# A change to a kernel

A Trainium2 kernel in raw Bass. Each change is traced through the code before it is run; then its result is given, and at the end why.

## The inputs

From the reference program:

~~~python
kernel_name = 'mk_adj_preln_d2_adj_512_a20f2c'
_drawn_inputs = setup_inputs
def setup_inputs(seed: int = 0):
    np.random.seed(seed)
    _w = jnp.asarray
    def _rec_inputs():
        import jax
        import jax.numpy as jnp
        _gk = jax.random.key(seed)
        x = -0.0002928 + 1 * jax.random.normal(jax.random.fold_in(_gk, 1), (4096, 512), jnp.float32)
        _a = jax.random.bernoulli(jax.random.fold_in(_gk, 2), 0.00390625, (4096, 4096))
        _a = jnp.logical_or(_a, jnp.swapaxes(_a, -1, -2))
        _a = jnp.logical_or(_a, jnp.eye(4096, dtype=bool))
        _af = _a.astype(jnp.float32)
        _af = _af * jax.random.uniform(jax.random.fold_in(_gk, 3), (4096, 4096), jnp.float32, 0.05, 1)
        adj = _af
        return x, adj
    x, adj = _rec_inputs()
    def _L0_gnn_setup():
        import jax, jax.numpy as jnp
        import numpy as np
        N = 8192
        D = 512
        key = jax.random.key(seed)
        k_h, k_a, k_q, k_k, k_v = jax.random.split(key, 5)
        H = jax.random.normal(k_h, (N, D), dtype=jnp.float32)
        A = jax.random.uniform(k_a, (N, N), dtype=jnp.float32)
        W_Q = jax.random.uniform(k_q, (D, D), dtype=jnp.float32)
        W_K = jax.random.uniform(k_k, (D, D), dtype=jnp.float32)
        W_V = jax.random.uniform(k_v, (D, D), dtype=jnp.float32)
        return {'H': H, 'A': A, 'W_Q': W_Q, 'W_K': W_K, 'W_V': W_V}
    _L0_gnn_all = _L0_gnn_setup()
    _L0_gnn_in = {k: v for k, v in _L0_gnn_all.items() if k in ('W_Q', 'W_K', 'W_V', )}
    del _L0_gnn_all
    def _L1_gnn_setup():
        import jax, jax.numpy as jnp
        import numpy as np
        N, DIN, F, H = (4096, 512, 64, 8)
        EPS = float(np.finfo(np.float64).eps)
        key = jax.random.key(seed)
        ks = jax.random.split(key, 6)
        scale_k = (6.0 / (DIN + F)) ** 0.5
        scale_a = (6.0 / (F + 1)) ** 0.5
        return {'x': jax.random.normal(ks[0], (N, DIN), jnp.float32), 'adj': jax.random.normal(ks[1], (N, N), jnp.float32), 'kernels': jax.random.uniform(ks[2], (H, DIN, F), jnp.float32, -scale_k, scale_k), 'attn_self': jax.random.uniform(ks[3], (H, F), jnp.float32, -scale_a, scale_a), 'attn_neigh': jax.random.uniform(ks[4], (H, F), jnp.float32, -scale_a, scale_a), 'biases': jnp.zeros((H, F), jnp.float32)}
    _L1_gnn_all = _L1_gnn_setup()
    _L1_gnn_in = {k: v for k, v in _L1_gnn_all.items() if k in ('kernels', 'attn_self', 'attn_neigh', 'biases', )}
    del _L1_gnn_all
    return {
        "x": x,
        "adj": adj,
        "L0_gnn_W_Q": _L0_gnn_in["W_Q"],
        "L0_gnn_W_K": _L0_gnn_in["W_K"],
        "L0_gnn_W_V": _L0_gnn_in["W_V"],
        "L1_gnn_kernels": _L1_gnn_in["kernels"],
        "L1_gnn_attn_self": _L1_gnn_in["attn_self"],
        "L1_gnn_attn_neigh": _L1_gnn_in["attn_neigh"],
        "L1_gnn_biases": _L1_gnn_in["biases"],
    }
def setup_inputs(seed=0):
    import zlib
    import numpy as np
    out = dict(_drawn_inputs(seed))
    spreads = {'L1_gnn_biases': (0.0, 0.8)}
    factors = {'L0_gnn_W_Q': 8.0,
     'L0_gnn_W_K': 7.871,
     'L1_gnn_kernels': 8.0,
     'L1_gnn_attn_self': 8.0,
     'L1_gnn_attn_neigh': 8.0}
    for name, (base, spread) in spreads.items():
        noise = np.random.default_rng([zlib.crc32(name.encode()), seed]).standard_normal(out[name].shape)
        drawn = base * np.exp(spread * noise) if base else spread * noise
        out[name] = jnp.asarray(drawn.astype(out[name].dtype))
    for name, factor in factors.items():
        out[name] = (out[name] * factor).astype(out[name].dtype)
    return out
~~~

## The kernel

This version passes the check below. Parts that the changes do not touch are left out, as marked.

~~~python
from contextlib import ExitStack
import numpy as np
import concourse.bass as bass
from concourse import mybir
ALU = mybir.AluOpType
ACT = mybir.ActivationFunctionType
AX = mybir.AxisListType
F32 = mybir.dt.float32
F16 = mybir.dt.float16
P = 128
N, D = 4096, 512
HEADS, F = 8, 64
BLOCKS = N // P
DT = D // P
CHUNK = 512
CHUNKS = N // CHUNK
TPC = CHUNK // P
LN_EPS = 1e-5
SUM_EPS = float(np.finfo(np.float64).eps)
P_SCALE = 2.0 ** 15
G_TOP = 1024.0
LEAST = 1e-30
M_TOP = 1024.0
W_TOP = 64.0
GROUPS = 2
GH = HEADS // GROUPS
PIECE_ROWS = 32
ROWS_USED = 18
NEAR_ONES, FAR_ONES = (1, 4, 6, 10, 15), (0, 3, 5, 9, 14)
# ... lines 30 to 36 stand in the diff
        self.number = 2 * pair + offset
        self.parity = offset % 2
        self.pair = pair + offset // 2
def ge(eng, sem, value):
    if isinstance(value, int) and value <= 0:
        return
    eng.wait_ge(sem, value)
def hold(eng, held):
    eng.sem_inc(held, 1)
def pipeline(eng, step, lag):
    def static(j):
        step(lambda k: RowBlock(j // 2, j % 2 - k) if 0 <= j - k < BLOCKS else None)
    for j in range(4):
        static(j)
    with eng.Fori(2, BLOCKS // 2) as pair:
        for offset in range(2):
            step(lambda k: RowBlock(pair, offset - k))
    for j in range(BLOCKS, BLOCKS + lag):
        static(j)
def open_allocator(nc, stack, prefix):
    def sb(name, shape, dt=F32):
        return stack.enter_context(nc.sbuf_tensor(prefix + name, shape, dt))
    def ps(name, shape=(P, CHUNK)):
        return stack.enter_context(nc.psum_tensor(prefix + name, list(shape), F32))
    def sem(name):
        return stack.enter_context(nc.semaphore(prefix + name))
    return sb, ps, sem
def make_identity(nc, ident):
    with nc.semaphore("ident_zeroed") as zeroed, nc.semaphore("ident_done") as done, nc.Block() as block:
        @block.gpsimd
        def _(pool):
            pool.memset(ident[:, :], 0.0).then_inc(zeroed, 1)
            pool.wait_ge(zeroed, 1)
            pool.affine_select(out=ident[:, :], in_=ident[:, :], compare_op=ALU.not_equal, fill=1.0,
                               base=0, pattern=[[-1, P]], channel_multiplier=1).then_inc(done, 1)
            pool.wait_ge(done, 1)
def prepare_weights(nc, ident, wqT, wkT, wv, wvT, m_parts, v_parts, m_unit, v_unit):
    with ExitStack() as stack:
        sb, ps, sem = open_allocator(nc, stack, "m_")
        wq_sb = sb("wq", [P, DT, D])
        wk_sb = sb("wk", [P, DT, D])
        wvT_sb = sb("wvT", [P, DT, D])
        wv_sb = sb("wv", [P, DT, D])
        m_sb = sb("m", [P, DT, D])
        m_top = sb("m_top", [P, 1])
        m_diagonal = sb("m_diagonal", [P, P])
        m_inverse = sb("m_inverse", [P, 1])
        top = sb("top", [P, DT])
        unit = sb("unit", [P, DT])
        diagonal = sb("diagonal", [P, DT, P])
        ones = sb("ones", [P, P])
        scale = sb("scale", [P, D])
        psM, psW, psTop = [ps("psM0"), ps("psM1")], ps("psW"), ps("psTop")
        m_step, m_spread, parts_step = sem("m_step"), sem("m_spread"), sem("parts_step")
        loaded, product, copied = sem("loaded"), sem("product"), sem("copied")
# ... lines 92 to 106 left out
        def _(pe):
            pe.wait_ge(loaded, 32)
            for rows in range(DT):
                ge(pe, copied, rows - 1)
                for t in range(DT):
                    mm = pe.matmul(psM[rows % 2][:, :], wq_sb[:, t, rows * P:(rows + 1) * P], wk_sb[:, t, :],
                                   start=(t == 0), stop=(t == DT - 1))
                mm.then_inc(product, 1)
            pe.wait_ge(ones_ready, 1)
            pe.wait_ge(diagonal_ready, DT)
            for t in range(DT):
                mm = pe.matmul(psW[:, t * P:(t + 1) * P], ones[:, :], diagonal[:, t, :], start=True, stop=True)
            mm.then_inc(spread, 1)
# ... lines 120 to 122 left out
        def _(act):
            for rows in range(DT):
                act.wait_ge(product, rows + 1)
                act.activation(m_sb[:, rows, :], psM[rows % 2][:, :], ACT.Copy).then_inc(copied, 1)
# ... lines 127 to 171 left out
def project_rows(nc, ident, rows, weights, res):
    with ExitStack() as stack:
        sb, ps, sem = open_allocator(nc, stack, "q_")
# ... lines 175 to 210 left out
        x_rows = rows.rearrange("(b p) d -> b p d", p=P)
        @block.sync
        def _(sp):
            def step(at):
                b = at(0)
                ge(sp, h_ready, b.number - 1)
                sp.dma_start(xin[:, b.parity, :], x_rows[b.number]).then_inc(x_loaded[b.parity], 16)
            pipeline(sp, step, 0)
        @block.scalar
        def _(act):
            def step(at):
# ... lines 222 to 225 left out
                if a:
# ... lines 227 to 229 left out
                    act.activation(hT[:, a.parity, 0, :], psT[a.parity][:, :], ACT.Copy).then_inc(hT_high, 1)
                if z:
                    act.wait_ge(v_ready, z.number + 1)
                    hold(act, held_v)
                    act.activation(res["v_hi"][:, z.number, :], psV[z.parity][:, :], ACT.Copy).then_inc(v_high, 1)
                if b:
                    act.wait_ge(norm_ready, b.number + 1)
                    ge(act, hT_ready, b.number - 1)
                    act.activation(h[:, b.parity, :], xin[:, b.parity, :], ACT.Relu,
                                   bias=shift[:, b.parity:b.parity + 1],
                                   scale=rstd[:, b.parity:b.parity + 1]).then_inc(h_ready, 1)
                if z:
                    act.wait_ge(gT_ready, z.number + 1)
                    ge(act, stored[z.parity], 16 * z.pair)
                    act.activation(gT[:, z.parity, 0, :], psG[:, :], ACT.Copy).then_inc(gT_high, 1)
            pipeline(act, step, 2)
        @block.tensor
        def _(pe):
            def product(ps, row, parts, ready):
                passes = ((0, 0), (0, 1), (1, 0))
                for i, (h_part, w_part) in enumerate(passes):
# ... lines 251 to 254 left out
                    for t in range(DT):
                        mm = pe.matmul(ps[row.parity][:, :], hT[:, row.parity, h_part, t * P:(t + 1) * P],
                                       parts[:, w_part, t, :], start=(i == 0 and t == 0),
                                       stop=(i == len(passes) - 1 and t == DT - 1))
                mm.then_inc(ready, 1)
            def step(at):
                a, z = at(1), at(2)
                if a:
                    pe.wait_ge(h_ready, a.number + 1)
                    ge(pe, hT_low, a.number - 1)
                    for t in range(DT):
                        mm = pe.transpose(psT[a.parity][:, t * P:(t + 1) * P], h[:, a.parity, t * P:(t + 1) * P],
                                          ident[:, :])
                    mm.then_inc(hT_ready, 1)
                if z:
# ... lines 270 to 273 left out
                    for t in range(DT):
                        mm = pe.transpose(psG[:, t * P:(t + 1) * P], gs[:, t * P:(t + 1) * P], ident[:, :])
                    mm.then_inc(gT_ready, 1)
# ... lines 277 to 281 left out
        def _(pool):
            def step(at):
                a, z = at(1), at(2)
                if a:
                    for part, (ready, kept) in enumerate(((hT_high, "hT_hi"), (hT_low, "hT_lo"))):
                        pool.wait_ge(ready, a.number + 1)
                        pool.tensor_copy(res[kept][:, :, a.number, :],
                                         hT[:, a.parity, part, :].rearrange("p (t q) -> p t q", t=DT)
                                         ).then_inc(hT_kept, 1)
                if z:
# ... lines 292 to 294 left out
                    pool.dma_start(res["g_dram"][z.number], gT[:, z.parity, :, :]).then_inc(stored[z.parity], 16)
# ... lines 296 to 301 left out
        def _(dve):
            SMALL = 6
            def variance(b):
                n = b.number
                dve.wait_ge(x_loaded[b.parity], 16 * (b.pair + 1))
                dve.bn_stats(stats[:, :], xin[:, b.parity, :]).then_inc(dve_stat, 1)
# ... lines 308 to 311 left out
                dve.tensor_scalar(var[:, :], mv[:, 1:2], LN_EPS, None, ALU.add).then_inc(var_ready, 1)
            def norm(b):
# ... lines 314 to 320 left out
                dve.tensor_scalar(corr[:, :], vrr[:, :], -0.5, 1.5, ALU.mult, ALU.add).then_inc(dve_stat, 1)
                dve.wait_ge(dve_stat, SMALL * n + 5)
                dve.tensor_tensor(rstd[:, b.parity:b.parity + 1], r0[:, :], corr[:, :], ALU.mult).then_inc(dve_stat, 1)
                dve.wait_ge(dve_stat, SMALL * n + 6)
                dve.scalar_tensor_tensor(out=shift[:, b.parity:b.parity + 1], in0=mv[:, 0:1], scalar=-1.0,
                                         in1=rstd[:, b.parity:b.parity + 1],
                                         op0=ALU.mult, op1=ALU.mult).then_inc(norm_ready, 1)
            def scale_g(z):
# ... lines 329 to 331 left out
                dve.tensor_reduce(gtop[:, :], psY[z.parity][:, :], AX.X, ALU.max,
# ... lines 333 to 341 left out
                dve.tensor_scalar(gs[:, :], psY[z.parity][:, :], ginv[:, :], None, ALU.mult).then_inc(gs_ready, 1)
            def split_hT(a):
                dve.wait_ge(hT_high, a.number + 1)
                dve.tensor_tensor(hT[:, a.parity, 1, :], psT[a.parity][:, :], hT[:, a.parity, 0, :],
                                  ALU.subtract).then_inc(hT_low, 1)
            def split_v(z):
                dve.wait_ge(v_high, z.number + 1)
                dve.tensor_tensor(res["v_lo"][:, z.number, :], psV[z.parity][:, :], res["v_hi"][:, z.number, :],
                                  ALU.subtract).then_inc(v_low, 1)
            def split_g(z):
                dve.wait_ge(gT_high, z.number + 1)
                dve.tensor_tensor(gT[:, z.parity, 1, :], psG[:, :], gT[:, z.parity, 0, :],
# ... lines 354 to 368 left out
def attend(nc, ident, res):
# ... lines 370 to 374 left out
    with ExitStack() as stack:
        sb, ps, sem = open_allocator(nc, stack, "a_")
# ... lines 377 to 417 left out
        def _(sp):
            def step(at):
                b, a = at(0), at(1)
                if b:
                    ge(sp, scores_ready, CHUNKS * (b.number - 1))
                    sp.dma_start(gT[:, b.parity, :, :], res["g_dram"][b.number]).then_inc(g_loaded[b.parity], 16)
                    for q in range(CHUNKS // 2):
                        ge(sp, scores_taken, CHUNKS * (b.number - 1) + 2 * q + 2)
                        cols = slice(2 * q * CHUNK, (2 * q + 2) * CHUNK)
                        sp.dma_start(adj[:, cols], adj_rows[b.number, :, cols]).then_inc(adj_loaded[q], 16)
                if a:
                    for q in range(TURNS):
                        cols = slice(q * TURN, (q + 1) * TURN)
# ... lines 431 to 439 left out
        def _(pool):
# ... lines 441 to 445 left out
            def store_flags(b, q):
# ... lines 447 to 453 left out
                pool.dma_start(mask_rows[q * STRIP // MC:(q + 1) * STRIP // MC, :, b.number, :
                                         ].rearrange("c p m -> p c m"),
                               flags[:, q % 2, :].rearrange("p (c m) -> p c m", m=MC)).then_inc(flags_stored[q % 2], 16)
# ... lines 457 to 476 left out
        def _(pe):
            def score(b, c):
                if c == 0:
                    pe.wait_ge(g_loaded[b.parity], 16 * (b.pair + 1))
                ge(pe, scores_taken, CHUNKS * b.number + c - 1)
                parts = [(g, t, hT) for t in range(DT) for g, hT in ((1, "hT_hi"), (0, "hT_lo"), (0, "hT_hi"))]
                for i, (g, t, hT) in enumerate(parts):
                    mm = pe.matmul(psS[c % 2][:, :], gT[:, b.parity, g, t * P:(t + 1) * P],
                                   res[hT][:, t, c * TPC:(c + 1) * TPC, :],
                                   start=(i == 0), stop=(i == len(parts) - 1))
                mm.then_inc(scores_ready, 1)
            def weighted_mean(a):
                ge(pe, mean_ready, a.number - 1)
                for k in range(BLOCKS):
                    if k % (TURN // P) == 0:
                        pe.wait_ge(pT_loaded[k // (TURN // P)], 32 * (a.number + 1))
                    for i, (pT, v) in enumerate(((pT_lo, "v_hi"), (pT_hi, "v_lo"), (pT_hi, "v_hi"))):
                        mm = pe.matmul(psU[a.parity][:, :], pT[:, k * P:(k + 1) * P], res[v][:, k, :],
                                       start=(k == 0 and i == 0), stop=(k == BLOCKS - 1 and i == 2))
                    if k % (TURN // P) == TURN // P - 1:
                        mm.then_inc(pT_used, 1)
# ... lines 498 to 506 left out
        def _(act):
            def step(at):
                b = at(0)
                if b:
                    act.wait_ge(neg_ready, b.number + 1)
                    act.activation(scores[:, :], scores[:, :], ACT.Exp, bias=neg_max[:, b.parity:b.parity + 1],
                                   accum_out=sums[:, b.parity:b.parity + 1]).then_inc(exp_ready, 1)
                    act.wait_ge(exp_ready, b.number + 1)
                    for q in range(TURNS):
                        cols = slice(q * TURN, (q + 1) * TURN)
# ... lines 517 to 520 left out
        def _(dve):
            def step(at):
                b, a = at(0), at(1)
                if b:
                    ge(dve, scores_taken, CHUNKS * (b.number - 1))
                    dve.tensor_copy(row_scale[:, b.parity:b.parity + 1], res["row_scale"][:, bass.ds(b.number, 1)]
                                    ).then_inc(scale_ready, 1)
                    dve.wait_ge(scale_ready, b.number + 1)
                for c in range(CHUNKS):
                    cols = slice(c * CHUNK, (c + 1) * CHUNK)
                    if b:
# ... lines 532 to 538 left out
                        dve.tensor_tensor_reduce(out=scores[:, cols], in0=psS[c % 2][:, :], in1=adj[:, cols],
                                                 scale=row_scale[:, b.parity:b.parity + 1], scalar=-3.0e38,
                                                 op0=ALU.mult, op1=ALU.max, accum_out=maxes[:, c:c + 1]
                                                 ).then_inc(scores_taken, 1)
                if b:
                    dve.wait_ge(scores_taken, CHUNKS * (b.number + 1))
                    dve.tensor_reduce(neg_max[:, b.parity:b.parity + 1], maxes[:, :], AX.X, ALU.max,
                                      negate=True).then_inc(neg_ready, 1)
                    for q in range(TURNS):
                        cols = slice(q * TURN, (q + 1) * TURN)
# ... lines 549 to 552 left out
                if a:
                    dve.wait_ge(exp_ready, a.number + 1)
                    dve.reciprocal(recip[:, :], sums[:, a.parity:a.parity + 1]).then_inc(recip_ready, 1)
# ... lines 556 to 559 left out
                    dve.scalar_tensor_tensor(out=x1_out[:, :], in0=psU[a.parity][:, :], scalar=recip[:, :],
# ... lines 561 to 565 left out
                    dve.tensor_tensor(x1_out[:, :], x1_out[:, :], x_in[:, :], ALU.add).then_inc(x1_ready, 1)
# ... lines 567 to 576 left out
def graph_rows(nc, ident, st, terms, res):
    XS = 4
    with ExitStack() as stack:
        sb, ps, sem = open_allocator(nc, stack, "g_")
# ... lines 581 to 604 left out
        def _(sp):
            for b in range(BLOCKS):
# ... lines 607 to 611 left out
                if b == XS - 1:
                    for i, name in enumerate(("attn_self", "attn_neigh")):
# ... lines 614 to 643 left out
        def _(dve):
            dve.tensor_scalar(var[:, :], moments[:, :, 1], LN_EPS, None, ALU.add).then_inc(var_ready, 1)
# ... lines 646 to 652 left out
            dve.tensor_scalar(corr[:, :], vrr[:, :], -0.5, 1.5, ALU.mult, ALU.add).then_inc(norm_step, 1)
# ... lines 654 to 659 left out
            for b in range(BLOCKS + 1):
                if b < BLOCKS:
# ... lines 662 to 666 left out
                    dve.tensor_reduce(st[:, 0, :, b], prod_self[:, :].rearrange("p (h f) -> p h f", h=HEADS),
                                      AX.X, ALU.add).then_inc(s_ready, 1)
                if b:
                    dve.wait_ge(neigh_ready, b)
                    dve.tensor_reduce(st[:, 1, :, b - 1],
                                      prod_neigh[:, (b - 1) % 2, :].rearrange("p (h f) -> p h f", h=HEADS),
                                      AX.X, ALU.add).then_inc(t_ready, 1)
# ... lines 674 to 676 left out
        def _(pe):
            def turn(b):
# ... lines 679 to 681 left out
                for t in range(DT):
                    mm = pe.transpose(psT[b % 2][:, t * P:(t + 1) * P], h[:, b % 2, t * P:(t + 1) * P], ident[:, :])
                mm.then_inc(hT_ready, 1)
            turn(0)
            pe.wait_ge(w_loaded, 16)
            for b in range(BLOCKS):
                if b + 1 < BLOCKS:
                    turn(b + 1)
# ... lines 690 to 692 left out
                for t in range(DT):
                    mm = pe.matmul(psY[b % 2][:, :], hT[:, b % 2, t * P:(t + 1) * P], wk1[:, t, :],
                                   start=(t == 0), stop=(t == DT - 1))
                mm.then_inc(y_ready, 1)
        @block.gpsimd
        def _(pool):
            pool.wait_ge(norm_step, 6)
            pool.memset(terms[:, :, :, ROWS_USED:PIECE_ROWS, :], 0.0).then_inc(filled, 1)
            for side, at in enumerate((NEAR_ONES, FAR_ONES)):
# ... lines 702 to 711 left out
def distance_terms(nc, ident, st, terms, res):
# ... lines 713 to 717 left out
    with ExitStack() as stack:
        sb, ps, sem = open_allocator(nc, stack, "d_")
# ... lines 720 to 739 left out
        psX = [stack.enter_context(nc.psum_tensor(f"d_psX{i}", [P, SPAN * P], F16)) for i in range(4)]
# ... lines 741 to 748 left out
        def rows(side, first, count=1, step=1):
# ... lines 750 to 766 left out
        def _(sp):
            for i in range(MASK_SLOTS):
                sp.dma_start(res["mask_tile"][:, i, :, :],
                             res["mask_dram"][0, :, i * MASK_BLOCKS:(i + 1) * MASK_BLOCKS, :]
                             ).then_inc(res["mask_loaded"][i], 16)
        @block.vector
        def _(dve):
# ... lines 774 to 797 left out
            dve.tensor_tensor(both[:, :, :], u[:, :, :], u_half[:, :, :], ALU.add).then_inc(piece, 1)
# ... lines 799 to 812 left out
            dve.tensor_tensor(rows(S, 3)[:, :, 0, :], by_head(square, S), by_head(square_half, S), ALU.subtract
                              ).then_inc(near_written, 1)
            dve.tensor_tensor(rows(S, 14)[:, :, 0, :], by_head(rest_two, S), by_head(rest_two_half, S), ALU.subtract
                              ).then_inc(near_written, 1)
            dve.tensor_tensor(rows(T, 4)[:, :, 0, :], by_head(square, T), by_head(square_half, T), ALU.subtract
                              ).then_inc(far_written, 1)
            dve.tensor_tensor(rows(T, 15)[:, :, 0, :], by_head(rest_two, T), by_head(rest_two_half, T), ALU.subtract
                              ).then_inc(far_written, 1)
            dve.tensor_scalar(rows(T, 2, 2, 6), spread_over(u_half, T, 2), -2.0, None, ALU.mult).then_inc(far_written, 1)
            dve.tensor_scalar(rows(T, 12)[:, :, 0, :], by_head(u_half, T), -2.0 * DOWN, None, ALU.mult
                              ).then_inc(far_written, 1)
            dve.tensor_scalar(rows(T, 7, 2, 6), spread_over(low_half, T, 2), -2.0, None, ALU.mult
                              ).then_inc(far_written, 1)
            dve.tensor_scalar(rows(T, 17)[:, :, 0, :], by_head(low_half, T), -2.0 * DOWN, None, ALU.mult
                              ).then_inc(far_written, 1)
            dve.tensor_scalar(rows(T, 11, 2, 5), spread_over(low_rest, T, 2), -2.0 * UP, None, ALU.mult
                              ).then_inc(far_written, 1)
            dve.tensor_copy(rows(T, 1)[:, :, 0, :], by_head(square_half, T)).then_inc(far_written, 1)
            dve.tensor_copy(rows(T, 6)[:, :, 0, :], by_head(rest_half, T)).then_inc(far_written, 1)
            dve.tensor_copy(rows(T, 10)[:, :, 0, :], by_head(rest_two_half, T)).then_inc(far_written, 1)
            for i in range(0, 4 * ROUNDS, 2):
                keep(dve.tensor_copy, dve, i, kept[0])
        @block.scalar
        def _(act):
            act.wait_ge(ones_ready, 1)
            act.activation(warm[:, :], ones[:, 0:1], ACT.Exp).then_inc(warmed, 1)
            act.wait_ge(piece, 8)
            act.activation(rows(S, 2, 2, 5), spread_over(u_half, S, 2), ACT.Copy).then_inc(near_written, 1)
            act.activation(rows(S, 11)[:, :, 0, :], by_head(u_half, S), ACT.Copy, scale=DOWN).then_inc(near_written, 1)
            act.activation(rows(S, 8, 2, 5), spread_over(low_half, S, 2), ACT.Copy).then_inc(near_written, 1)
            act.activation(rows(S, 16)[:, :, 0, :], by_head(low_half, S), ACT.Copy, scale=DOWN).then_inc(near_written, 1)
            act.activation(rows(S, 0)[:, :, 0, :], by_head(square_half, S), ACT.Copy).then_inc(near_written, 1)
            act.wait_ge(piece, 11)
            act.activation(rows(S, 12, 2, 5), spread_over(low_rest, S, 2), ACT.Copy, scale=UP).then_inc(near_written, 1)
            act.activation(rows(S, 5)[:, :, 0, :], by_head(rest_half, S), ACT.Copy).then_inc(near_written, 1)
            act.wait_ge(piece, 13)
            act.activation(rows(S, 9)[:, :, 0, :], by_head(rest_two_half, S), ACT.Copy).then_inc(near_written, 1)
            for i in range(1, 4 * ROUNDS, 2):
                keep(lambda out, in_: act.activation(out, in_, ACT.Copy), act, i, kept[1])
        @block.tensor
        def _(pe):
            pe.wait_ge(ones_ready, 1)
            pe.wait_ge(top_step, 2)
            pe.matmul(psTop[:, 0:P], ones[:, :], diagonal[:, :], start=True, stop=True).then_inc(spread, 1)
            pe.wait_ge(piece, 1)
            for i in range(4 * ROUNDS):
                side, group, part = place(i)
                if i == 0:
                    pe.wait_ge(near_written, NEAR_WRITES - 1)
                if i == 2 * ROUNDS:
                    pe.wait_ge(far_written, FAR_WRITES - 1)
                if i >= 4:
                    pe.wait_ge(kept[i % 2], (i - 4) // 2 + 1)
                for j in range(SPAN):
                    mm = pe.transpose(psX[i % 4][:, j * P:(j + 1) * P],
                                      terms[:, side, group * GH:(group + 1) * GH, :, part * SPAN + j
                                            ].rearrange("p a r -> p (a r)"), ident_half[:, :])
                mm.then_inc(turned, 1)
def aggregate(nc, ident, res):
    MT = MC // P
    HALF = MC // 2
    PAIRS = GH // 2
    PARTS = GROUPS * (N // MC)
    STEPS = PARTS * BLOCKS
    WS = 8
# ... lines 878 to 888 stand in the diff
        mask_tile, mask_loaded, mask_dram = res["mask_tile"], res["mask_loaded"], res["mask_dram"]
# ... lines 890 to 896 stand in the diff
        sumsT = sb("sumsT", [P, HALF])
        y = sb("y", [P, MT, GH * F])
        x1 = sb("x1", [P, MT, GH * F])
        recip = sb("recip", [P, MT, GH])
        psD = ps("psD", (P, GH * MC))
        psO = [ps(f"psO{i}") for i in range(PAIRS)]
        psR, psN = ps("psR"), ps("psN")
        const_ready, bias_loaded = sem("const_ready"), sem("bias_loaded")
# ... lines 905 to 912 stand in the diff
        near, far, feats = res["near"], res["far"], res["feats"]
        x1_view = res["x1_dram"].rearrange("(c t p) (g d) -> c g p t d", t=MT, p=P, g=GROUPS)
        y_view = res["out"].rearrange("(c t p) (g d) -> c g p t d", t=MT, p=P, g=GROUPS)
        def at(g):
            o, k = divmod(g, BLOCKS)
# ... lines 918 to 945 stand in the diff
        @block.sync
        def _(sp):
            for i in range(MASK_SLOTS, STEPS // MASK_BLOCKS):
                chunk, _, k = at(MASK_BLOCKS * i)
                sp.wait_ge(masked, MASK_BLOCKS * (i - MASK_SLOTS + 1))
                sp.dma_start(mask_tile[:, i % MASK_SLOTS, :, :], mask_dram[chunk, :, k:k + MASK_BLOCKS, :]
                             ).then_inc(mask_loaded[i % MASK_SLOTS], 16)
        @block.gpsimd
        def _(pool):
            pool.memset(pick[:, :, :], 0.0).then_inc(const_ready, 1)
            pool.wait_ge(const_ready, 1)
            pool.memset(pick[:, :, :].rearrange("p a r -> p (a r)")[:, 0::33], 1.0).then_inc(const_ready, 1)
            pool.dma_start(bias[:, :], res["biases"].partition_broadcast(P)).then_inc(bias_loaded, 16)
            def add(g):
                q, k = divmod(g, BLOCKS)
# ... lines 961 to 985 stand in the diff
            pool.wait_ge(y_stored, 16 * PARTS)
        @block.scalar
        def _(act):
            def weigh(g):
# ... lines 990 to 998 stand in the diff
                               ACT.Exp, scale=res["neg_unit"][:, :]).then_inc(exped, 1)
            def copy_out(q):
                if q:
                    act.wait_ge(nat_ready, MT * q)
# ... lines 1003 to 1016 stand in the diff
                slot, i = g % WS, g // MASK_BLOCKS
                dve.wait_ge(mask_loaded[i % MASK_SLOTS], 16 * (i // MASK_SLOTS + 1))
                dve.wait_ge(exped, g + 1)
                dve.scalar_tensor_tensor(out=w[:, slot, :, :],
                                         in0=mask_tile[:, i % MASK_SLOTS, g % MASK_BLOCKS, :
                                                       ].unsqueeze(1).broadcast_to([P, GH, MC]),
                                         scalar=0.0, in1=w[:, slot, :, :], op0=ALU.is_gt, op1=ALU.mult
                                         ).then_inc(masked, 1)
            def add(g):
                q, k = divmod(g, BLOCKS)
                total = dve_partial[:, :]
# ... lines 1028 to 1034 stand in the diff
                dve.wait_ge(dve_added, dve_adds(g) - 1)
                dve.tensor_tensor(total, total, w[:, g % WS, DVE_HEAD, :], ALU.add).then_inc(dve_added, 1)
            def divide(q, t):
                dve.wait_ge(nat_ready, MT * q + t + 1)
                sums = psN[:, PAIRS * P:PAIRS * P + GH]
                dve.tensor_scalar(recip[:, t, :], sums, SUM_EPS, None, ALU.add).then_inc(eps_added, 1)
                dve.wait_ge(eps_added, MT * q + t + 1)
                dve.reciprocal(recip[:, t, :], recip[:, t, :]).then_inc(recip_ready, 1)
                dve.wait_ge(recip_ready, MT * q + t + 1)
                if q:
                    dve.wait_ge(y_stored, 16 * q)
                dve.tensor_tensor(y[:, t, :].rearrange("p (a f) -> p a f", a=GH),
                                  psN[:, 0:PAIRS * P].rearrange("p (a f) -> p a f", a=GH),
                                  recip[:, t, :].unsqueeze(2).broadcast_to([P, GH, F]), ALU.mult
                                  ).then_inc(divided, 1)
            def add_bias(q):
                if q == 0:
                    dve.wait_ge(bias_loaded, 16)
                dve.wait_ge(divided, MT * (q + 1))
                group = q % GROUPS
                columns = bias[:, group * GH * F:(group + 1) * GH * F]
                dve.tensor_tensor(y[:, :, :], y[:, :, :], columns.unsqueeze(1).broadcast_to([P, MT, GH * F]), ALU.add
                                  ).then_inc(biased, 1)
            def add_x1(q):
                dve.wait_ge(x1_loaded, 16 * (q + 1))
                dve.wait_ge(biased, q + 1)
                dve.scalar_tensor_tensor(out=y[:, :, :], in0=y[:, :, :], scalar=0.0, in1=x1[:, :, :],
                                         op0=ALU.max, op1=ALU.add).then_inc(y_ready, 1)
            for half in range(2):
                dve.tensor_reduce(back[:, half, :],
                                  ident[:, :].rearrange("p (u h r) -> p h r u", u=2, h=2)[:, half, 0:GH, :],
                                  AX.X, ALU.add).then_inc(back_ready, 1)
# ... lines 1067 to 1073 stand in the diff
                t, off = divmod(k - TURN_AT - 1, TURN_EVERY)
                if off == 0 and 0 <= t < MT:
                    divide(q, t)
                if k == ADD_AT:
# ... lines 1078 to 1083 stand in the diff
            add_x1(PARTS - 1)
        @block.tensor
        def _(pe):
            def distances(g):
                chunk, group, k = at(g)
                if g:
                    pe.wait_ge(exped, g)
                for a in range(GH):
                    rows = slice(32 * a, 32 * a + ROWS_USED)
                    mm = pe.matmul(psD[:, a * MC:(a + 1) * MC], far[rows, group, k * P:(k + 1) * P],
                                   near[rows, group, chunk * MC:(chunk + 1) * MC], start=True, stop=True)
                mm.then_inc(dist_ready, 1)
            def gather(g):
                chunk, group, k = at(g)
                q, slot = g // BLOCKS, g % WS
                pe.wait_ge(masked, g + 1)
                for pair in range(PAIRS):
                    if k == 0 and q:
                        pe.wait_ge(outT_copied, (PAIRS + 1) * (q - 1) + pair + 1)
                    for i in range(2):
                        head = group * GH + 2 * pair + i
                        mm = pe.matmul(psO[pair][F * i:F * i + F, :], feats[:, k, F * head:F * head + F],
# ... lines 1106 to 1130 stand in the diff
                if MT * q + t:
                    pe.wait_ge(divided, MT * q + t)
                for i in range(PAIRS):
                    pe.transpose(psN[:, i * P:(i + 1) * P], outT[:, i, t * P:(t + 1) * P], ident[:, :])
                half, column = divmod(t * P, HALF)
                pe.matmul(psN[:, PAIRS * P:PAIRS * P + GH], sumsT[:, column:column + P], back[:, half, :],
                          start=True, stop=True).then_inc(nat_ready, 1)
            pe.wait_ge(const_ready, 2)
            pe.wait_ge(back_ready, 2)
            FIRST_SUMS = next(two for turn in sums_at for two in turn)
            for g in range(LEAD):
                distances(g)
            for g in range(STEPS):
                if g + LEAD < STEPS:
                    distances(g + LEAD)
                q, k = g // BLOCKS - 1, g % BLOCKS
                t, off = divmod(k - TURN_AT, TURN_EVERY)
# ... lines 1148 to 1153 stand in the diff
    g_dram = nc.dram_tensor("g_dram", [BLOCKS, P, 2, D], F16).ap()
    x1_dram = nc.dram_tensor("x1_dram", [N, D], F32).ap()
    mask_dram = nc.dram_tensor("mask_dram", [N // MC, P, BLOCKS, MC], I8).ap()
    with nc.sbuf_tensor("ident", [P, P], F32) as ident, nc.sbuf_tensor("moments", [P, 2 * BLOCKS], F32) as moments:
        make_identity(nc, ident)
        with ExitStack() as stack:
            def resident(name, shape, dt):
                return stack.enter_context(nc.sbuf_tensor(name, shape, dt))
            res = {"x": x, "adj": adj, "adjT": adjT, "mask_dram": mask_dram, "moments": moments, "g_dram": g_dram, "x1_dram": x1_dram,
                   "v_hi": resident("v_hi", [P, BLOCKS, D], F16), "v_lo": resident("v_lo", [P, BLOCKS, D], F16),
                   "v_unit": resident("v_unit", [P, D], F32),
                   "hT_hi": resident("hT_hi", [P, DT, BLOCKS, P], F16),
                   "hT_lo": resident("hT_lo", [P, DT, BLOCKS, P], F16),
                   "row_scale": resident("row_scales", [P, BLOCKS], F32)}
            with nc.sbuf_tensor("m_parts", [P, 2, DT, D], F16) as m_parts, \
                    nc.sbuf_tensor("v_parts", [P, 2, DT, D], F16) as v_parts, \
                    nc.sbuf_tensor("score_unit", [P, 1], F32) as m_unit, nc.semaphore("row_scale_ready") as ready:
                prepare_weights(nc, ident, wqT, wkT, wv, wvT, m_parts, v_parts, m_unit, res["v_unit"])
                project_rows(nc, ident, x, m_parts,
                             res | {"v_parts": v_parts, "m_unit": m_unit, "row_scale_ready": ready})
            attend(nc, ident, res)
        with ExitStack() as stack:
            def resident(name, shape, dt):
                return stack.enter_context(nc.sbuf_tensor(name, shape, dt))
            res = {"feats": resident("feats", [P, BLOCKS, HEADS * F], F32),
                   "near": resident("near", [P, GROUPS, N], F16), "far": resident("far", [P, GROUPS, N], F16),
                   "neg_unit": resident("neg_unit", [P, 1], F32),
                   "mask_tile": resident("mask_tile", [P, MASK_SLOTS, MASK_BLOCKS, MC], I8),
                   "mask_loaded": [stack.enter_context(nc.semaphore(f"mask_loaded{i}")) for i in range(MASK_SLOTS)],
                   "mask_dram": mask_dram,
                   "moments": moments, "x1_dram": x1_dram, "biases": biases, "out": out,
                   "w_dram": wk1, "attn_self": attn_self, "attn_neigh": attn_neigh}
            with nc.sbuf_tensor("st", [P, 2, HEADS, BLOCKS], F32) as st, \
                    nc.sbuf_tensor("terms", [P, 2, HEADS, PIECE_ROWS, BLOCKS], F16) as terms:
                graph_rows(nc, ident, st, terms, res)
                distance_terms(nc, ident, st, terms, res)
            aggregate(nc, ident, res)
def kernel(x, adj, L0_gnn_W_Q, L0_gnn_W_K, L0_gnn_W_V, L1_gnn_kernels, L1_gnn_attn_self, L1_gnn_attn_neigh,
           L1_gnn_biases):
    import concourse.bacc as bacc
    from concourse.bass_utils import run_bass_kernel_spmd
    def laid(a):
        return np.ascontiguousarray(np.asarray(a))
    arrays = {
        "x": laid(x), "adj": laid(adj), "adjT": laid(np.asarray(adj).T),
        "wqT": laid(np.asarray(L0_gnn_W_Q).T), "wkT": laid(np.asarray(L0_gnn_W_K).T),
        "wv": laid(L0_gnn_W_V), "wvT": laid(np.asarray(L0_gnn_W_V).T),
        "wk1": laid(np.asarray(L1_gnn_kernels).transpose(1, 0, 2).reshape(D, HEADS * F)),
        "attn_self": laid(L1_gnn_attn_self).reshape(-1), "attn_neigh": laid(L1_gnn_attn_neigh).reshape(-1),
        "biases": laid(L1_gnn_biases).reshape(-1),
    }
    nc = bacc.Bacc("TRN2", target_bir_lowering=False, num_devices=1)
    args = [nc.dram_tensor(name, a.shape, F32, kind="ExternalInput").ap() for name, a in arrays.items()]
    out = nc.dram_tensor("out", (N, D), F32, kind="ExternalOutput").ap()
# ... lines 1208 to 1210 left out
~~~

## The check

Each version is built for the chip and then run in the instruction-level simulator with its race detector on. The run must end, and the outputs must be finite and agree with the reference within bounds. A version can fail by a data race, a semaphore race, a deadlock, NaN or inf, wrong values, a read of memory that it has not written, or a refusal by the build. The simulator fills memory that was never written with NaN and refuses most reads of bytes that still belong to an earlier tile. The race detector takes semaphore waits and drains, with what follows from them, as order. Queue order serves between TensorE's matmuls and transposes, except in the row-tile case below; on another engine it does not order a compute instruction's write after an earlier compute instruction's read, whatever the distance. It also counts as data races, when nothing orders them, two engines on one PSUM bank and 32-partition quadrant, reads included; two matmuls from different row tiles of one tiling mode into one bank and quadrant; and two Pool instructions in which different Q7 cores both read or both write the same 16 partitions, the cores being counted from each operand's start partition. A wait on an engine's compute instruction covers its earlier compute instructions. Most reads of SBUF or PSUM bytes last written under another tensor's name are refused, padding included.

## Change 1, to the kernel above

~~~diff
--- before.py
+++ after.py
@@ -30,7 +30,7 @@
 UNIT_TOP = 64.0
 MC = CHUNK
 MASK_SLOTS = 2
-MASK_BLOCKS = 8
+MASK_BLOCKS = 4
 I8 = mybir.dt.int8
 class RowBlock:
     def __init__(self, pair, offset):
@@ -878,11 +878,10 @@
     LEAD = 3
     TURN_AT, TURN_EVERY = 4, 6
     DMA_HEADS = 2, 3
-    DMA_ENDS = BLOCKS - 4
     CHAINS = 3
     DVE_HEAD = 1
-    DVE_ENDS = BLOCKS - 2
     LINGER = 3
+    FLUSH_AT = 2
     ADD_AT = TURN_AT + TURN_EVERY * MT
     with ExitStack() as stack:
         sb, ps, sem = open_allocator(nc, stack, "w_")
@@ -890,7 +889,7 @@
         w = sb("w", [P, WS, GH, MC])
         pick = sb("pick", [P, GH, 32])
         back = sb("back", [P, 2, GH])
-        partial = sb("partial", [P, CHAINS, 2, MC])
+        partial = sb("partial", [P, 2, CHAINS, 2, MC])
         dve_partial = sb("dve_partial", [P, MC])
         bias = sb("bias", [P, HEADS * F])
         outT = sb("outT", [P, PAIRS, MC])
@@ -905,8 +904,8 @@
         dist_ready, exped, masked, w_used = sem("dist_ready"), sem("exped"), sem("masked"), sem("w_used")
         mixed, outT_copied = sem("mixed"), sem("outT_copied")
         back_ready = sem("back_ready")
-        dve_added = sem("dve_added")
-        dma_added = [sem(f"dma_added{i}") for i in range(CHAINS)]
+        dve_added, flushed = sem("dve_added"), sem("flushed")
+        dma_added = [[sem(f"dma_added{parity}{i}") for i in range(CHAINS)] for parity in range(2)]
         nat_ready, eps_added, recip_ready, divided = sem("nat_ready"), sem("eps_added"), sem("recip_ready"), sem("divided")
         biased, x1_loaded, y_ready, y_stored = sem("biased"), sem("x1_loaded"), sem("y_ready"), sem("y_stored")
         block = stack.enter_context(nc.Block())
@@ -918,28 +917,23 @@
             return o // GROUPS, o % GROUPS, k
         def dma_adds(g, chain):
             q, k = divmod(g, BLOCKS)
-            in_part = (DMA_ENDS - chain + CHAINS - 1) // CHAINS
-            return 16 * (in_part * q + (min(k, DMA_ENDS - 1) - chain + CHAINS) // CHAINS)
+            in_part = (BLOCKS - chain + CHAINS - 1) // CHAINS
+            return 16 * (in_part * (q // 2) + (k - chain + CHAINS) // CHAINS)
         def dve_adds(g):
             q, k = divmod(g, BLOCKS)
-            taken = min((k + 1) // 2, DVE_ENDS // 2)
-            return (DVE_ENDS // 2 - 1) * q + (max(taken - 1, 1) if taken else 0)
+            taken = (k + 1) // 2
+            return (BLOCKS // 2 - 1) * q + (max(taken - 1, 1) if taken else 0)
         def on_tensor(k):
-            return [a for a in range(GH) if not (k < DMA_ENDS and a in DMA_HEADS)
-                    and not (k < DVE_ENDS and k % 2 and a == DVE_HEAD)]
+            return [a for a in range(GH) if a not in DMA_HEADS and not (k % 2 and a == DVE_HEAD)]
         def sums_of_part():
             waiting, turns = [], []
             for k in range(BLOCKS):
                 waiting += [(k, a) for a in on_tensor(k)]
                 turns.append([])
-                while len(waiting) >= 2:
+                while k > FLUSH_AT and len(waiting) >= 2 and len(turns[k]) < 2:
                     turns[k].append(waiting[:2])
                     waiting = waiting[2:]
-            waiting += [(BLOCKS, DVE_HEAD)]
-            waiting += [(BLOCKS + 1 + i, a) for i in range(CHAINS) for a in DMA_HEADS]
-            while waiting:
-                turns[-1].append(waiting[:2])
-                waiting = waiting[2:]
+            assert not waiting
             assert all(k - unit[0] <= LINGER for k in range(BLOCKS - 1) for two in turns[k] for unit in two)
             return turns
         sums_at = sums_of_part()
@@ -961,25 +955,24 @@
                 chain = k % CHAINS
                 pool.wait_ge(masked, g + 1)
                 if k < CHAINS:
-                    if q:
-                        pool.wait_ge(w_used, BLOCKS * q)
-                    pool.dma_start(partial[:, chain, :, :], w[:, g % WS, DMA_HEADS[0]:GH, :]
-                                   ).then_inc(dma_added[chain], 16)
+                    if q >= 2:
+                        pool.wait_ge(flushed, q - 1)
+                    pool.dma_start(partial[:, q % 2, chain, :, :], w[:, g % WS, DMA_HEADS[0]:GH, :]
+                                   ).then_inc(dma_added[q % 2][chain], 16)
                     return
-                pool.wait_ge(dma_added[chain], dma_adds(g, chain) - 16)
-                pool.dma_start(partial[:, chain, :, :], w[:, g % WS, DMA_HEADS[0]:GH, :], accum_op=ALU.add
-                               ).then_inc(dma_added[chain], 16)
+                pool.wait_ge(dma_added[q % 2][chain], dma_adds(g, chain) - 16)
+                pool.dma_start(partial[:, q % 2, chain, :, :], w[:, g % WS, DMA_HEADS[0]:GH, :], accum_op=ALU.add
+                               ).then_inc(dma_added[q % 2][chain], 16)
             for q in range(PARTS):
-                for k in range(ADD_AT + 3 if q else DMA_ENDS):
-                    if k < DMA_ENDS:
-                        add(q * BLOCKS + k)
+                for k in range(ADD_AT + 3 if q else BLOCKS):
+                    add(q * BLOCKS + k)
                 if q:
                     pool.wait_ge(y_ready, q)
                     chunk, group, _ = at((q - 1) * BLOCKS)
                     pool.dma_start(y_view[chunk, group], y[:, :, :]).then_inc(y_stored, 16)
                 chunk, group, _ = at(q * BLOCKS)
                 pool.dma_start(x1[:, :, :], x1_view[chunk, group]).then_inc(x1_loaded, 16)
-                for k in range(ADD_AT + 3 if q else DMA_ENDS, DMA_ENDS):
+                for k in range(ADD_AT + 3 if q else BLOCKS, BLOCKS):
                     add(q * BLOCKS + k)
             pool.wait_ge(y_ready, PARTS)
             pool.dma_start(y_view[chunk, group], y[:, :, :]).then_inc(y_stored, 16)
@@ -990,9 +983,8 @@
                 slot = g % WS
                 if g >= WS:
                     act.wait_ge(w_used, g - WS + 1 + LINGER)
-                    if (g - WS) % BLOCKS < DMA_ENDS:
-                        chain = (g - WS) % BLOCKS % CHAINS
-                        act.wait_ge(dma_added[chain], dma_adds(g - WS, chain))
+                    of, chain = (g - WS) // BLOCKS % 2, (g - WS) % BLOCKS % CHAINS
+                    act.wait_ge(dma_added[of][chain], dma_adds(g - WS, chain))
                     act.wait_ge(dve_added, dve_adds(g - WS))
                 act.wait_ge(dist_ready, g + 1)
                 act.activation(w[:, slot, :, :], psD[:, :].rearrange("p (a m) -> p a m", a=GH),
@@ -1003,14 +995,18 @@
                 for i in range(PAIRS):
                     act.wait_ge(mixed, PAIRS * q + i + 1)
                     act.activation(outT[:, i, :], psO[i][:, :], ACT.Copy).then_inc(outT_copied, 1)
-                act.wait_ge(w_used, BLOCKS * (q + 1))
+            def copy_sums(q):
+                act.wait_ge(flushed, q + 1)
                 act.activation(sumsT[:, :], psR[:, 0:HALF], ACT.Copy).then_inc(outT_copied, 1)
             for g in range(STEPS):
                 weigh(g)
                 q, behind = divmod(g - LEAD, BLOCKS)
                 if behind == BLOCKS - 1 and q >= 0:
                     copy_out(q)
+                if behind == FLUSH_AT and q >= 1:
+                    copy_sums(q - 1)
             copy_out(PARTS - 1)
+            copy_sums(PARTS - 1)
         @block.vector
         def _(dve):
             def mask(g):
@@ -1028,7 +1024,7 @@
                 dve.wait_ge(masked, g + 1)
                 if k == 3:
                     if q:
-                        dve.wait_ge(w_used, BLOCKS * q)
+                        dve.wait_ge(flushed, q)
                     dve.tensor_tensor(total, w[:, (g - 2) % WS, DVE_HEAD, :], w[:, g % WS, DVE_HEAD, :], ALU.add
                                       ).then_inc(dve_added, 1)
                     return
@@ -1067,7 +1063,7 @@
             for g in range(STEPS):
                 mask(g)
                 q, k = g // BLOCKS - 1, g % BLOCKS
-                if k % 2 == 0 and 4 <= k <= DVE_ENDS:
+                if k % 2 == 0 and g and k != 2:
                     add(g - 1)
                 if q < 0:
                     continue
@@ -1078,6 +1074,7 @@
                     add_bias(q)
                 if k == ADD_AT + 1:
                     add_x1(q)
+            add(STEPS - 1)
             for t in range(MT):
                 divide(PARTS - 1, t)
             add_bias(PARTS - 1)
@@ -1106,25 +1103,26 @@
                                        w[:, slot, 2 * pair + i, :], start=(k == 0), stop=(k == BLOCKS - 1))
                     if k == BLOCKS - 1:
                         mm.then_inc(mixed, 1)
-                for turn, two in enumerate(sums_at[k]):
+                for two in sums_at[k]:
                     for u, (block_of, a) in enumerate(two):
-                        if block_of == BLOCKS:
-                            pe.wait_ge(dve_added, dve_adds(g))
-                            source = dve_partial[:, :]
-                        elif block_of > BLOCKS:
-                            chain = block_of - BLOCKS - 1
-                            pe.wait_ge(dma_added[chain], dma_adds(g, chain))
-                            source = partial[:, chain, a - DMA_HEADS[0], :]
-                        else:
-                            source = w[:, (g - k + block_of) % WS, a, :]
                         if two is FIRST_SUMS and u == 0 and q:
                             pe.wait_ge(outT_copied, (PAIRS + 1) * q)
-                        for half in range(2):
-                            rows = slice(32 * (2 * u + half), 32 * (2 * u + half) + 32)
-                            mm = pe.matmul(psR[rows, 0:HALF], pick[:, a, :], source[:, half * HALF:(half + 1) * HALF],
-                                           start=(two is FIRST_SUMS), skip_group_check=True,
-                                           stop=(k == BLOCKS - 1 and turn == len(sums_at[k]) - 1))
+                        mm = half_sums(u, a, w[:, (g - k + block_of) % WS, a, :], start=(two is FIRST_SUMS))
                 mm.then_inc(w_used, 1)
+            def half_sums(u, a, source, start=False, stop=False):
+                for half in range(2):
+                    rows = slice(32 * (2 * u + half), 32 * (2 * u + half) + 32)
+                    mm = pe.matmul(psR[rows, 0:HALF], pick[:, a, :], source[:, half * HALF:(half + 1) * HALF],
+                                   start=start, stop=stop, skip_group_check=True)
+                return mm
+            def flush(q):
+                last = q * BLOCKS + BLOCKS - 1
+                for chain in range(CHAINS):
+                    pe.wait_ge(dma_added[q % 2][chain], dma_adds(last, chain))
+                    for u, a in enumerate(DMA_HEADS):
+                        half_sums(u, a, partial[:, q % 2, chain, a - DMA_HEADS[0], :], stop=(chain == CHAINS - 1 and u == 1))
+                pe.wait_ge(dve_added, dve_adds(last))
+                half_sums(0, DVE_HEAD, dve_partial[:, :], stop=True).then_inc(flushed, 1)
             def turn_back(q, t):
                 if t == 0:
                     pe.wait_ge(outT_copied, (PAIRS + 1) * (q + 1))
@@ -1148,6 +1146,9 @@
                 if q >= 0 and off == 0 and 0 <= t < MT:
                     turn_back(q, t)
                 gather(g)
+                if q >= 0 and k == FLUSH_AT:
+                    flush(q)
+            flush(PARTS - 1)
             for t in range(MT):
                 turn_back(PARTS - 1, t)
 def program(nc, x, adj, adjT, wqT, wkT, wv, wvT, wk1, attn_self, attn_neigh, biases, out):
~~~

### Trace

1. Hunks in order.
- `MASK_BLOCKS` 8 to 4: `mask_tile`, `mask_loaded`, SP load loop.
- `DMA_ENDS` and `DVE_ENDS` go; `FLUSH_AT = 2` comes.
- `partial` becomes [P,2,CHAINS,2,MC].
- New semaphore `flushed`; `dma_added` becomes 2 by 3.
- `dma_adds`, `dve_adds`, `on_tensor`, `sums_of_part` rewritten.
- Pool `add`: parity index, wait on `flushed`; loops reach 32 blocks.
- ACT `weigh`: parity waits; `copy_sums` split from `copy_out`.
- DVE `add`: waits `flushed`; called at k=0,4,6..30, plus one tail call.
- PE: `half_sums`, `flush`, tail flush. psR touched.

2. Constants: BLOCKS=32, PARTS=16, STEPS=512, GH=4, PAIRS=2, MT=4, HALF=256, ADD_AT=28.

3. Space in `aggregate`, bytes per partition. Outside it: ident 512, moments 256, feats 65536, near 16384, far 16384, neg_unit 4, mask_tile 2·4·512=4096, together 103172. Inside: w 65536, pick 512, back 32, partial 24576, dve_partial 2048, bias 2048, outT 4096, sumsT 1024, y 4096, x1 4096, recip 64, together 108128. The sum is 211300. The Trainium skill's SBUF page gives about 208 KiB usable, 212992, leaving 1692 for padding and small constants. It fits, narrowly. Four more semaphores are small against the 256 on the core, of which some are reserved.

4. Mask slots. SP starts at i=2: waits `masked` 4·(2-1)=4, loads blocks 8..11 into slot 0. DVE at g=8 has i=2 and waits `mask_loaded[0]` ≥ 32. i=4 waits `masked` 12, after i=2 was consumed, so one load per semaphore is in flight. Last i=127 waits 504; DVE at 508 waits 16·64 on slot 1. `distance_terms` loads i=0,1 as blocks 0..7 with the same constant. Counts agree.

5. `sums_of_part`. Even k yields heads 0,1; odd k yields head 0. At k=0,1,2 waiting is 2,3,5, with no turns. k=3: 6, two turns taken, 2 left; oldest age 3-0=3, equal to LINGER. k=4: 4, all taken. k=5: 1 left; k=6: 3, one pair, 1 left; k=7: 2, taken. This repeats each four blocks, so k=31 ends empty and `assert not waiting` holds. At empty turns `mm` is the psO matmul and gets only `w_used`; at k=31 the turn is nonempty, so `mixed` and `w_used` land on different matmuls.

6. Can `weigh` overwrite a slot still lingering? It waits `w_used` ≥ g-8+4, meaning gather(g-5) is complete, three blocks past the slot's. Age at most 3 covers every sums read.

7. `dma_adds`: in_part is 11, 11, 10 for chains 0,1,2. Blocks 0..30, 1..31, 2..29 by threes have those counts. For k=31 the last-block formula gives 34//3=11, 33//3=11, 32//3=10. `q // 2` counts earlier parts of that parity. At k=3, `dma_adds - 16` is one increment past the base, matching the plain starting copy. Each accumulate waits for the full previous count of its chain, as the DMA page demands, so no accumulate overlaps another of its chain.

8. Does reusing `partial` race? For q=2, k<3 Pool waits `flushed` ≥ 1, meaning flush(0), whose last matmul follows the reads of partial[0]. It also waited on all three chains' DMAs, so the next increments on those semaphores are ordered too. q=0,1 write fresh memory.

9. DVE counts. Adds happen for k=3,5..31: 15 per part. `dve_adds`: k=0 gives 15q, k=1..4 gives 15q+1, k=5 gives 15q+2, k=31 gives 15q+15. Calls: g=4 calls add(3); g=32 calls add(31); k=2 is skipped, so k=1 is never added alone; it is read in the k=3 add. The tail `add(STEPS - 1)` supplies k=31 of part 15. `dve.wait_ge(flushed, q)` at k=3 orders the overwrite after flush(q-1).

10. Deadlock at a part boundary, q=1. PE step 32 gather needs `outT_copied` ≥ 1, from copy_out(0), which ACT issues after weigh(34). That weigh needs distances(34), issued at PE step 31, and `w_used` ≥ 30. Available. PE step 34: distances(37) needs `exped` 37, ie weigh(36); gather(34) needs `masked` 35; then flush(0) needs `dve_added` 15 (DVE step 32) and the block-31 DMA. Neither depends on the flush.

11. ACT: after weigh(37), `copy_sums(0)` waits `flushed` 1. weigh(37) needs distances(37), issued before the flush, and `w_used` 33, satisfied. DVE at g=36 waits `flushed` 1 after mask(36); the flush needs only masked 35. PE step 35: distances(38) needs weigh(37), then `outT_copied` ≥ 3, supplied by two copies plus copy_sums(0). No cycle.

12. Pool: for q≥1 it runs k=0..30, waits `y_ready` ≥ q, then adds k=31. `y_ready` q comes from DVE step 32q+29, whose divides at k=5,11,17,23 follow turn_back at 4,10,16,22. The block-31 DMA is first needed by flush at the next part's k=2, later than all of these. Part 0 loads x1 after all 32 adds; add_x1(0) is at step 61. Pool's first waits for q≥2 concern a flush about a part old.

13. psR contents. FIRST_SUMS at k=3 starts all four quadrants: u=0,1 and half=0,1. Each is a full 32-partition quadrant and separate, so each start clears only its own bits. flush(q-1) at k=2 accumulates with start=False before the next start at k=3. Chain partials go to rows of heads 2 and 3, dve_partial to head 1; `back` sums over u. Heads 2,3 have blocks 0..31; head 1 odd blocks are in dve_partial, even ones direct; head 0 all direct. Nothing is dropped or doubled. Stops cover quadrants 2,3 in the last chain and 0,1 in the last call.

14. psR bank against ACT: copy_sums reads after `flushed`; the next write waits `outT_copied` 3q. sumsT is overwritten by copy_sums(q) only after copy_out(q) waited `nat_ready` MT·q. The removed `w_used` wait guarded only this psR copy.

15. w slot release: weigh(g) waits the parity semaphore for g-8. At g=40 it is part 1 k=8, slot of 32: of=1, chain 0, value 16. At g=39: of=0, chain 1, value 176, k=31. Both are produced by DMAs already issuable. DVE reads of head 1 are covered by the `dve_added` wait.

16. Tail: PE flush(15) waits DVE's 240 and Pool's block 511; then copy_out(15) and copy_sums(15) give 48, which turn_back(15,0) awaits. Pool's final y_ready wait follows block 511. It ends.

17. Weighing: no fault follows from the printed lines. The riskiest access is flush reading and then releasing `partial` and `dve_partial` during the next part, closed by `pool.wait_ge(flushed, q - 1)` and `dve.wait_ge(flushed, q)`. The residual doubt is the 1692-byte SBUF margin. The forecast is a pass.

Verdict before the run: it passes the check (chance of passing: 88 in 100).

### Result

The version passed the check. It also gave the right result on a Trainium2 chip.

## Why change 1 passed

A near version failed with a semaphore race:

~~~text
SemaphoreRace: Activation (I-6986) waits for semaphore $219 w_dma_added2 >= 160, which can be met by Pool (I-5323) (incremented it to 160) and also by Pool (I-5336) (incremented it to 176): on hardware the wait may pass after either.
~~~

From that version to this one:

~~~diff
--- before.py
+++ after.py
@@ -906,5 +906,5 @@
         back_ready = sem("back_ready")
         dve_added, flushed = sem("dve_added"), sem("flushed")
-        dma_added = [sem(f"dma_added{i}") for i in range(CHAINS)]
+        dma_added = [[sem(f"dma_added{parity}{i}") for i in range(CHAINS)] for parity in range(2)]
         nat_ready, eps_added, recip_ready, divided = sem("nat_ready"), sem("eps_added"), sem("recip_ready"), sem("divided")
         biased, x1_loaded, y_ready, y_stored = sem("biased"), sem("x1_loaded"), sem("y_ready"), sem("y_stored")
@@ -919,5 +919,5 @@
             q, k = divmod(g, BLOCKS)
             in_part = (BLOCKS - chain + CHAINS - 1) // CHAINS
-            return 16 * (in_part * q + (k - chain + CHAINS) // CHAINS)
+            return 16 * (in_part * (q // 2) + (k - chain + CHAINS) // CHAINS)
         def dve_adds(g):
             q, k = divmod(g, BLOCKS)
@@ -959,9 +959,9 @@
                         pool.wait_ge(flushed, q - 1)
                     pool.dma_start(partial[:, q % 2, chain, :, :], w[:, g % WS, DMA_HEADS[0]:GH, :]
-                                   ).then_inc(dma_added[chain], 16)
+                                   ).then_inc(dma_added[q % 2][chain], 16)
                     return
-                pool.wait_ge(dma_added[chain], dma_adds(g, chain) - 16)
+                pool.wait_ge(dma_added[q % 2][chain], dma_adds(g, chain) - 16)
                 pool.dma_start(partial[:, q % 2, chain, :, :], w[:, g % WS, DMA_HEADS[0]:GH, :], accum_op=ALU.add
-                               ).then_inc(dma_added[chain], 16)
+                               ).then_inc(dma_added[q % 2][chain], 16)
             for q in range(PARTS):
                 for k in range(ADD_AT + 3 if q else BLOCKS):
@@ -984,6 +984,6 @@
                 if g >= WS:
                     act.wait_ge(w_used, g - WS + 1 + LINGER)
-                    chain = (g - WS) % BLOCKS % CHAINS
-                    act.wait_ge(dma_added[chain], dma_adds(g - WS, chain))
+                    of, chain = (g - WS) // BLOCKS % 2, (g - WS) % BLOCKS % CHAINS
+                    act.wait_ge(dma_added[of][chain], dma_adds(g - WS, chain))
                     act.wait_ge(dve_added, dve_adds(g - WS))
                 act.wait_ge(dist_ready, g + 1)
@@ -1119,5 +1119,5 @@
                 last = q * BLOCKS + BLOCKS - 1
                 for chain in range(CHAINS):
-                    pe.wait_ge(dma_added[chain], dma_adds(last, chain))
+                    pe.wait_ge(dma_added[q % 2][chain], dma_adds(last, chain))
                     for u, a in enumerate(DMA_HEADS):
                         half_sums(u, a, partial[:, q % 2, chain, a - DMA_HEADS[0], :], stop=(chain == CHAINS - 1 and u == 1))
~~~

The delicate place is the part boundary. `partial` has a half per parity, so Pool issues part 1's first copies without a `flushed` wait, because of `if q >= 2:`. In the near version both halves incremented one `dma_added[chain]`.

Chain 2 has 10 DMAs in part 0, the last for block 29, which brings the count to 160. The next, for block 34, writes the other half and brings it to 176, and Pool waits only for `masked` before issuing it. Both can be in flight when ACT's `weigh(37)` waits for 160 to release block 29's slot. The message gives these values; the block numbers are recounted from the code.

The deciding rule stands in both the message and the Trainium skill's DMA page: when two DMAs in flight share a semaphore, a wait can pass on the later one's early completions.

`.then_inc(dma_added[q % 2][chain], 16)` puts block 34 on another semaphore, and `in_part * (q // 2)` keeps the counts in step. Chain 2 of parity 0 is next incremented for block 66. That comes after `pool.wait_ge(flushed, q - 1)`, and `flush(0)` has waited for all of part 0's chain totals. It also comes after `masked` 67, which needs `exped` 67 and so lies behind ACT's wait in `weigh(37)`.

The trace in hindsight. The forecast was right. Step 8 decided it: it notes that `flush(0)` waited on all chains, "so the next increments on those semaphores are ordered too". Steps 7 and 15 check the counts (11, 11, 10; 16 and 176), but no step asks whether ACT's wait for 160 could be met by part 1's first copy, which is what the parity semaphores prevent. Step 3's total of 211300 bytes recounts; its doubt over 1692 bytes is settled by the build and the chip run. No step rested on left-out lines.

To carry over. When an accumulator filled by DMAs is double-buffered so that a new round starts before the old one's last DMA is awaited, check that the two rounds do not share a completion semaphore, and that each reuse follows, for every wait on the old count, either that wait or the increments it counted.
